# A change to a kernel

A Trainium2 kernel in raw Bass. Each change is traced through the code before it is run; then its result is given, and at the end why.

## The inputs

From the reference program:

~~~python
kernel_name = 'mk_gnn_preln_d4_gnn_r16_358d30'
~~~

The reference program's inputs, by name, type and shape:

~~~text
x: float32 [3125, 64]
src: int32 [100000]
dst: int32 [100000]
edge_attr_64: float32 [100000, 64]
L0_gnn_Ws: float32 [4, 64, 256]
L0_gnn_attn_l: float32 [4, 4, 64]
L0_gnn_attn_r: float32 [4, 4, 64]
L0_gnn_gat_bias: float32 [4, 256]
L0_gnn_h_bias: float32 [64]
L1_gnn_msg_W1: float32 [192, 128]
L1_gnn_msg_b1: float32 [128]
L1_gnn_msg_W2: float32 [128, 64]
L1_gnn_msg_b2: float32 [64]
L1_gnn_node_W1: float32 [128, 128]
L1_gnn_node_b1: float32 [128]
L1_gnn_node_W2: float32 [128, 64]
L1_gnn_node_b2: float32 [64]
L1_gnn_ln_scale: float32 [64]
L1_gnn_ln_offset: float32 [64]
L2_gnn_Wl: float32 [3, 64, 64]
L2_gnn_Wr: float32 [3, 64, 64]
L2_gnn_b: float32 [3, 64]
L2_gnn_gamma: float32 [3, 64]
L2_gnn_beta: float32 [3, 64]
L2_gnn_Wp: float32 [64, 192]
L2_gnn_bp: float32 [64]
L3_gnn_W: float32 [64, 64]
L3_gnn_b: float32 [64]
~~~

## The kernel

This version passes the check below. Parts that the changes do not touch are left out, as marked.

~~~python
from contextlib import ExitStack
import numpy as np
import concourse.bass as bass
from concourse import mybir
from concourse.alu_op_type import AluOpType as ALU
f32 = mybir.dt.float32
bf16 = mybir.dt.bfloat16
f16 = mybir.dt.float16
i32 = mybir.dt.int32
ACT = mybir.ActivationFunctionType
AX = mybir.AxisListType
N, E, D = 3125, 100000, 64
P = 125
T = N // P
GT = 5
NG = T // GT
ROWLEN = P
NROW = E // ROWLEN
HALF = NROW // 2
BLK = 4
NBLK = E // BLK
CH = 8
BPC = CH // BLK
WC = 4
WE = WC * CH
HEADS = 4
L0, L2 = 4, 3
HID = 128
KEYCAP = 4095
KEYMUL = 4096
FAR = -1.0e30
MAXG = E // CH + (E // P) // CH + 3 * T + 2
RBITS = 14
RMUL = 1 << RBITS
assert MAXG <= RMUL
AW = HEADS * (D + 1)
ROW0 = D + 1 + HEADS + 1
WIN = 784
WT, WP = 7, 112
ASL = 2
BANK = 512
EXACT = 2048
RING = 5
PASSES = L2 + 1
def build(nc, x_in, src_in, dst_in, attr_in, W0, al0, ar0, gb0, hb0, mW1, mb1, mW2, mb2, nW1, nb1,
          nW2, nb2, lnS, lnO, Wl2, Wr2, b2_, gam2, bet2, Wp2, bp2, W3, b3, out):
    ctx = ExitStack()
    with ctx:
        def sb(name, shape, dt=f32):
            return ctx.enter_context(nc.sbuf_tensor(name, shape, dt))
        def pb(name, shape):
            return ctx.enter_context(nc.psum_tensor(name, shape, f32))
        def sem(name):
            return ctx.enter_context(nc.semaphore(name))
        def dram(name, shape, dt=f32):
            return nc.dram_tensor(name, shape, dt, kind="Internal").ap()
# ... lines 57 to 60 left out
        runs_d = dram("runs_d", [NBLK, WE], i32)
        rec_d = dram("rec_d", [MAXG + WC, P, CH + BPC], i32)
        tab0_d = dram("tab0_d", [N + 1, ROW0])
        tab1_d = dram("tab1_d", [N + 1, D + 1])
# ... lines 65 to 86 left out
        def share(part, parts, shape, dt=f32):
            words = int(np.prod(shape)) if dt in (f32, i32) else (int(np.prod(shape)) + 1) // 2
            lo = at[part]
            at[part] = lo + words
            assert at[part] <= 26000, (part, at[part])
            v = arena[0:parts, lo:lo + words]
            v = v if dt == f32 else v.bitcast(dt)[:, 0:int(np.prod(shape))]
            names = ["a", "b", "c"][:len(shape)]
            if len(shape) > 1:
                v = v.rearrange(f"p ({' '.join(names)}) -> p {' '.join(names)}", **dict(zip(names, shape)))
            return v
# ... lines 98 to 121 left out
        blk_ix = sb("blk_ix", [P, T], i32)
        blks = sb("blks", [P, T, WC * BPC])
        nrounds = sb("nrounds", [1, 2], i32)
        ranges = sb("ranges", [1, T], i32)
# ... lines 126 to 138 left out
        y_ = y[:, :, :].rearrange("p t d -> p (t d)")
        idx = sb("idx", [P, 2, CH + BPC], i32)
        rows = sb("rows", [P, 2, CH, ROW0])
        zz = sb("zz", [P, CH + 1, HEADS])
# ... lines 143 to 155 left out
        spare = onehot.rearrange("p s w -> p (s w)")[:, 6 * L0 * 128:].bitcast(i32)
        recs = spare[:, 0:T * WC * (CH + BPC)].rearrange("p (t k c) -> p t k c", t=T, k=WC)
        raw_src = y_.bitcast(i32)[:, 0:T * WE].rearrange("p (t s) -> p t s", t=T)
        vmask = wide[:, 0:2 * T * WE].rearrange("p (k t s) -> p k t s", k=2, t=T)
# ... lines 160 to 177 left out
        OHC = NROW // T
# ... lines 179 to 204 left out
        lnSb = sb("lnSb", [P, D])
        lnOb = sb("lnOb", [P, D])
        wnat = sb("wnat", [D, 10, D])
        wT = sb("wT", [D, 10, D])
        bnc = sb("bnc", [D, 3, L2])
        bpb = sb("bpb", [P, D])
        b3b = sb("b3b", [P, D])
        W0s = sb("W0s", [128, L0, 2, D + 2 * HEADS])
        early = cat[0:D, :, :].rearrange("p t c -> p (t c)")
        alr = early[:, 0:2 * L0 * HEADS * D].rearrange("p (k l h d) -> p k l h d", k=2, l=L0, h=HEADS)
        W0k = early[:, 2 * L0 * HEADS * D:3 * L0 * HEADS * D].rearrange("p (l h d) -> p l h d", l=L0, h=HEADS)
        WL = sb("WL", [D, L0 + 1, 2 * HEADS])
        gbb = agg[:, :, :].rearrange("p t d -> p (t d)")[:, 0:L0 * HEADS * D]\
            .rearrange("p (l h d) -> p l h d", l=L0, h=HEADS)
        gbs = sb("gbs", [P, L0, D + 2 * HEADS])
        foldT = onehot.rearrange("p s w -> p (s w)")[0:D, 0:6 * L0 * 128].bitcast(f32).rearrange("p (k c) -> p k c", c=128)
        hbb = sb("hbb", [P, D])
        ps = pb("ps", [128, 8 * BANK])
        def bank(b, parts=128, n=1):
            return ps[0:parts, b * BANK:(b + n) * BANK]
        firsts_ps = bank(0, P, 2).rearrange("p (b c) -> p b c", b=2)[:, :, 0:HALF]
        acc_ps = bank(0, P)[:, 0:AW].rearrange("p (h d) -> p h d", h=HEADS)
        ctT_ps = bank(1, WP).bitcast(f16)[:, 0:WT * 128].rearrange("p (k c) -> p k c", k=WT)
        cnt_ps = bank(2, P, 2).rearrange("p (b c) -> p b c", b=2)[:, :, 0:WIN // 2]
        uT_ps = bank(4)[:, 0:256].rearrange("p (k c) -> p k c", k=2)[:, :, 0:P]
        hn_ps = bank(5, P)[:, 0:D + 2 * HEADS]
        foldT_ps = bank(4, D, 3).rearrange("p (k c) -> p k c", c=128)
        fold_ps = bank(7)[:, 0:3 * L0 * 2 * HEADS].rearrange("p (l k c) -> p l k c", l=L0, k=3)
        tr_ps = bank(0, 128, 2)[:, 0:GT * 128].rearrange("p (j c) -> p j c", j=GT)
        mmT_ps = bank(2, 128, 2)[:, 0:GT * 128].rearrange("p (j c) -> p j c", j=GT)
        mm_ps = mmT_ps[0:P]
        mm2_ps = bank(4, P, 2)[:, 0:GT * 128].rearrange("p (j c) -> p j c", j=GT)
        wT_ps = bank(0, D, 2)[:, 0:10 * D].rearrange("p (j c) -> p j c", j=10)
        atT_ps = [bank(q)[:, 0:P * CH // 2].rearrange("p (k c) -> p k c", k=CH // 2) for q in range(2)]
        hid_ps = [bank(4 + q)[:, 0:P * CH // 2].rearrange("p (k c) -> p k c", k=CH // 2) for q in range(2)]
        msg_ps = [bank(6 + q, P)[:, 0:D * CH // 2].rearrange("p (k c) -> p k c", k=CH // 2) for q in range(2)]
        hist_ps = bank(2, 64)[:, 0:64]
        allT_ps = ps[:, 0:N]
        tiles_ps = ps[:, 0:T * 128].rearrange("p (t c) -> p t c", t=T)
        tiles64_ps = ps[0:P, 0:T * D].rearrange("p (t c) -> p t c", t=T)
        s_first = sem("firsts_loaded")
        s_const = sem("constants_made")
        s_firstf = sem("firsts_cast")
        s_firstp = sem("firsts_in_psum")
        s_krow = sem("row_numbers_made")
        s_drows = sem("receiver_rows_landed")
        s_start = sem("starts_made")
        s_startst = sem("starts_stored")
        s_end = sem("ends_loaded")
        s_key = sem("keys_made")
        s_keyst = sem("keys_stored")
        s_keyb = sem("keys_spread")
        s_rank = sem("ranks_made")
        s_metast = sem("meta_scattered")
        s_meta = sem("meta_loaded")
        s_nch = sem("node_chunks_made")
        s_tmax = sem("tile_chunks_made")
        s_cs = sem("chunk_starts_made")
        s_perm = sem("perm_made")
        s_bix = sem("block_index_made")
        s_srcs = sem("senders_copied")
        s_runs = sem("senders_by_block_stored")
        s_raw = sem("senders_landed")
        s_recm = sem("records_made")
        s_recst = sem("records_stored")
        s_x = sem("x_gathered")
        s_w0 = sem("attention_weights_loaded")
        s_WL = sem("attention_vectors_folded")
        s_pad = sem("padding_rows_stored")
        s_var = sem("variance_made")
        s_std = sem("deviation_made")
        s_h = sem("normed_made")
        s_itr = sem("init_transposed")
        s_itrs = sem("init_transpose_copied")
        s_imm = sem("init_scores_made")
        s_tabr = sem("table_rows_made")
        s_tabst = sem("table_scattered")
        s_idx = [sem(f"index_loaded{i}") for i in range(2)]
        s_land = [sem(f"rows_landed{i}") for i in range(2)]
        s_rows = sem("rows_ready")
        s_free = sem("rows_free")
        s_z = sem("scores_ready")
        s_p = sem("probs_ready")
        s_u = sem("tile_sums_ready")
        s_uTp = sem("sums_transposed")
        s_uT = sem("sums_transpose_copied")
        s_hn = sem("new_rows_in_psum")
        s_foldTp = sem("fold_operands_transposed")
        s_foldT = sem("fold_transposes_copied")
        s_foldp = sem("folds_in_psum")
        s_fold = sem("folds_copied")
        s_gate = sem("gates_passed")
        s_w1 = sem("message_weights_loaded")
        s_w2 = sem("other_weights_loaded")
        s_wTp = sem("weights_transposed")
        s_wT = sem("weights_transpose_copied")
        s_tr = sem("group_transposed")
        s_trs = sem("group_transpose_copied")
        s_mm = sem("group_product_made")
        s_mms = sem("group_product_copied")
        s_mm2 = sem("group_second_product_made")
        s_mm2s = sem("group_second_product_used")
        s_bn = sem("features_centered")
        s_bns = sem("feature_deviation_made")
        s_scale = sem("feature_scale_made")
        s_hTall = sem("features_normed")
        s_tab1 = sem("message_table_made")
        s_tab2 = sem("sum_tables_made")
        s_land1 = [sem(f"message_rows_landed{i}") for i in range(2)]
        s_at = sem("edge_features_staged")
        s_atTp = sem("edge_features_transposed")
        s_atT = sem("edge_transpose_copied")
        s_pre = sem("node_parts_staged")
        s_hidp = sem("hidden_made")
        s_hid = sem("hidden_rectified")
        s_msg = sem("messages_made")
        s_oh = sem("one_hots_made")
        s_hist = sem("counts_made")
        s_histo = sem("counts_summed")
        s_histst = sem("counts_stored")
        s_deg = sem("counts_gathered")
        s_srcc = sem("senders_loaded")
        s_out = sem("output_ready")
        s_own = sem("tile_begun")
        s_ones = sem("one_hots_of_chunk_made")
        s_prod = sem("weighted_rows_made")
        s_proda = sem("last_slots_weighted")
        s_accp = sem("weighted_rows_summed")
        s_cnt = sem("window_counted")
        s_cntu = sem("one_hots_used")
        s_cb = sem("counts_copied")
        s_ctTp = sem("window_counts_transposed")
        s_ctT = sem("window_transpose_copied")
        s_cntst = sem("window_counts_stored")
        s_invd = sem("inverse_degrees_made")
        s_invst = sem("inverse_degrees_stored")
        s_invb = sem("inverse_degrees_spread")
        s_parts = sem("feature_parts_made")
        s_ring = [sem(f"counts_landed{i}") for i in range(RING)]
        s_ringf = sem("counts_tile_used")
        s_aggp = sem("sums_in_psum")
        s_aggT = sem("sums_copied")
        s_trall = sem("features_transposed_all")
        s_hTc = sem("features_transpose_kept")
        s_y = sem("layer_product_made")
        s_yc = sem("layer_product_kept")
        s_back = sem("features_back_by_node")
        s_backc = sem("new_table_rows_copied")
        s_xd = sem("layer_added_to_x")
        s_aggtr = sem("gathered_sums_transposed")
        s_outst = sem("output_stored")
        MAXC = MAXG - 1
        def wait_reg(eng, sem_, value):
            eng.wait_ge(sem_, value).then_inc(s_gate, 1)
        def is_dense(eng):
            return eng.value_load(dense_i[0:1, 0:1], min_val=0, max_val=1)
        def chunk_range(eng, t):
            both = eng.value_load(ranges[0:1, bass.ds(t, 1)], min_val=0, max_val=MAXC * RMUL + MAXC)
            return eng.snap(both // RMUL), eng.snap(both % RMUL)
        def chunk_count(eng):
            return eng.value_load(cs_i[0:1, T:T + 1], min_val=T + 1, max_val=MAXC)
        def round_count(eng):
            return eng.value_load(nrounds[0:1, 0:1], min_val=1, max_val=MAXC // WC + 1)
        def store_records(eng, rounds, odd):
            with eng.Fori(0, rounds) as r:
                wait_reg(eng, s_recm, r + 1)
                with eng.Fori(0, (T + 1 - odd) // 2) as t2:
                    t = t2 * 2 + odd
                    lo, hi = chunk_range(eng, t)
                    first = eng.snap(lo + r * WC)
                    left = eng.snap(hi - first)
                    at = eng.snap(first % MAXG)
                    rec = recs[:, bass.ds(t, 1), :, :].rearrange("p o k c -> p (o k) c")
                    for n in range(WC + 1):
                        with eng.If(left >= n if n == WC else (left <= 0 if n == 0 else left == n)):
                            if n == 0:
                                eng.sem_inc(s_recst, 16)
                            else:
                                eng.dma_start(rec_d[bass.ds(at, n)].rearrange("k p c -> p k c"), rec[:, 0:n, :])\
                                   .then_inc(s_recst, 16)
        block = ctx.enter_context(nc.Block())
        @block.sync
        def _(eng):
            with nc.allow_non_contiguous_dma("the receivers of every 125th edge, and node records"):
                eng.dma_start(firsts_i[:, :], dst_in.rearrange("(k m) -> m k", m=ROWLEN)[0:1, :])\
                   .then_inc(s_first, 16)
                for l in range(L0):
                    eng.dma_start(W0k[:, l, :, :], W0[l].rearrange("k (h d) -> k h d", h=HEADS)).then_inc(s_w0, 16)
                    for hh in range(2):
                        eng.dma_start(W0s[hh * D:(hh + 1) * D, l, :, 0:D],
                                      W0[l].rearrange("k (a b d) -> k b a d", a=2, b=2)[:, hh]).then_inc(s_w0, 16)
                eng.dma_start(alr[:, 0, :, :, :], al0.unsqueeze(0).to_broadcast([D, L0, HEADS, D])).then_inc(s_w0, 16)
                eng.dma_start(alr[:, 1, :, :, :], ar0.unsqueeze(0).to_broadcast([D, L0, HEADS, D])).then_inc(s_w0, 16)
                eng.dma_start(gbb[:, :, :, :], gb0.rearrange("l (h d) -> l h d", h=HEADS).unsqueeze(0)
                              .to_broadcast([P, L0, HEADS, D])).then_inc(s_w0, 16)
                eng.dma_start(hbb[:, :], hb0.unsqueeze(0).to_broadcast([P, D])).then_inc(s_w0, 16)
                eng.dma_start(W1b[:, :], mW1[D:2 * D, :]).then_inc(s_w1, 16)
                eng.dma_start(W1ca[0:D, :], mW1[2 * D:3 * D, :]).then_inc(s_w1, 16)
                eng.dma_start(W1ca[D:2 * D, :], mW1[0:D, :]).then_inc(s_w1, 16)
                eng.dma_start(W2s[:, :], mW2).then_inc(s_w1, 16)
                eng.dma_start(b1c[:, :], mb1.unsqueeze(1)).then_inc(s_w1, 16)
                eng.dma_start(b2b[:, :], mb2.unsqueeze(0).to_broadcast([P, D])).then_inc(s_w1, 16)
                eng.dma_start(nW1s[:, :], nW1).then_inc(s_w1, 16)
                eng.dma_start(nW2s[:, :], nW2).then_inc(s_w1, 16)
                eng.dma_start(nb1c[:, :], nb1.unsqueeze(1)).then_inc(s_w1, 16)
                eng.dma_start(nb2b[:, :], nb2.unsqueeze(0).to_broadcast([P, D])).then_inc(s_w1, 16)
                eng.dma_start(lnSb[:, :], lnS.unsqueeze(0).to_broadcast([P, D])).then_inc(s_w1, 16)
                eng.dma_start(lnOb[:, :], lnO.unsqueeze(0).to_broadcast([P, D])).then_inc(s_w1, 16)
                eng.dma_start(wnat[:, 0:3, :], Wl2.rearrange("l o k -> o l k")).then_inc(s_w2, 16)
                eng.dma_start(wnat[:, 3:6, :], Wr2.rearrange("l o k -> o l k")).then_inc(s_w2, 16)
                eng.dma_start(wnat[:, 6:9, :], Wp2.rearrange("o (l k) -> o l k", l=L2)).then_inc(s_w2, 16)
                eng.dma_start(wnat[:, 9, :], W3).then_inc(s_w2, 16)
                for k, v in enumerate((b2_, gam2, bet2)):
                    eng.dma_start(bnc[:, k, :], v.rearrange("l d -> d l")).then_inc(s_w2, 16)
                eng.dma_start(bpb[:, :], bp2.unsqueeze(0).to_broadcast([P, D])).then_inc(s_w2, 16)
                eng.dma_start(b3b[:, :], b3.unsqueeze(0).to_broadcast([P, D])).then_inc(s_w2, 16)
                eng.dma_start(srcs_i[:, :], src_in.rearrange("(p c) -> p c", p=P)).then_inc(s_srcc, 16)
                eng.wait_ge(s_start, 2)
                eng.dma_start(starts_d[0:N].rearrange("(p t) -> p t", t=T), start_i[:, :]).then_inc(s_startst, 16)
                eng.dma_start(starts_d[N:N + 1].unsqueeze(0), tail_end[:, :]).then_inc(s_startst, 16)
                eng.wait_ge(s_startst, 32)
                eng.dma_start(end_i[:, :], starts_d[1:N + 1].rearrange("(p t) -> p t", t=T)).then_inc(s_end, 16)
                eng.wait_ge(s_key, 1)
                eng.dma_start(keys_d.rearrange("(p t) -> p t", t=T), pf[5][:, :]).then_inc(s_keyst, 16)
                eng.wait_ge(s_keyst, 16)
                eng.dma_start(keys_b[:, :], keys_d.unsqueeze(0).to_broadcast([P, N])).then_inc(s_keyb, 16)
                eng.wait_ge(s_metast, 16 * T)
                eng.dma_start(meta[:, :, :], meta_d.rearrange("(t p) c -> p t c", p=P)).then_inc(s_meta, 16)
                eng.wait_ge(s_const, 1)
                eng.dma_start(tab0_d[N:N + 1, 0:D + 1], padrow[:, 0:D + 1]).then_inc(s_pad, 16)
                eng.dma_start(tab0_d[N:N + 1, D + 1:ROW0],
                              padrow[:, HID + 1:HID + 2 + HEADS]).then_inc(s_pad, 16)
                eng.dma_start(tab1_d[N:N + 1, :], padrow[:, 0:D + 1]).then_inc(s_pad, 16)
                eng.dma_start(tab2_d[N:N + 1, :], padrow[:, 0:D]).then_inc(s_pad, 16)
                eng.wait_ge(s_cs, 1)
                pairs = chunk_count(eng) // 2
                rounds = round_count(eng)
                store_records(eng, rounds, 0)
                wait_reg(eng, s_recst, rounds * 16 * T)
                def load_index(c, b):
                    eng.dma_start(idx[:, b, :], rec_d[bass.ds(c, 1)].rearrange("o p c -> (o p) c"))\
                       .then_inc(s_idx[b], 16)
                def relay_pass(k, landed, per_chunk):
                    with eng.Fori(0, pairs) as n:
                        following = eng.snap((n + 1) % pairs)
                        for b in range(2):
                            eng.wait_ge(landed[b], (k * pairs + n + 1) * 16 * per_chunk).then_inc(s_rows, 1)
                            load_index(following * 2 + b, b)
                for b in range(2):
                    load_index(b, b)
                with eng.Fori(0, L0) as layer:
                    relay_pass(layer, s_land, CH)
                relay_pass(0, s_land1, CH + BPC)
                eng.wait_ge(s_histo, 1)
                eng.dma_start(hist_d.rearrange("(a b) o -> a (b o)", b=64), hist[:, :]).then_inc(s_histst, 16)
                eng.wait_ge(s_invd, 1)
                eng.dma_start(invd_d.rearrange("(t p) -> p t", p=P), invd[:, :]).then_inc(s_invst, 16)
                eng.wait_ge(s_invst, 16)
                eng.dma_start(invd_b, invd_d.unsqueeze(0).to_broadcast([128, N])).then_inc(s_invb, 16)
                dense = is_dense(eng)
                with eng.If(dense == 0):
                    with eng.Fori(0, PASSES) as layer:
                        relay_pass(layer + L0, s_land, CH)
                    for b in range(2):
                        wait_reg(eng, s_idx[b], ((L0 + 1 + PASSES) * pairs + 1) * 16)
                for b in range(2):
                    wait_reg(eng, s_idx[b], ((L0 + 1) * pairs + 1) * 16)
                eng.wait_ge(s_outst, 16 * T)
        @block.gpsimd
        def _(eng):
            eng.memset(ident[:, :], 0.0)
            eng.memset(ones[:, :], 1.0)
            eng.memset(tail_end[:, :], E)
            eng.memset(padrow[:, 0:HID + 1], 0.0)
            eng.memset(padrow[:, HID + 1:HID + 1 + HEADS], FAR)
            eng.memset(padrow[:, HID + 1 + HEADS:HID + 2 + HEADS], -1.0)
            eng.memset(zeros16[:, :], 0.0)
            eng.iota(iota_w_i[:, :], pattern=[[1, WIN]], base=0, channel_multiplier=0)
            eng.memset(step3[:, 0:1], float(WC * BPC))
            eng.memset(step3[:, 1:3], float(-WE))
            eng.iota(iota_ei[:, :], pattern=[[1, WE]], base=0, channel_multiplier=0)
            eng.iota(nodeid_i[:, :], pattern=[[1, T]], base=0, channel_multiplier=T)
            eng.iota(iota8_i[:, :], pattern=[[1, CH]], base=0, channel_multiplier=0)
            eng.iota(iota64_i[:, :], pattern=[[1, 64]], base=0, channel_multiplier=0)
            eng.drain()
            eng.affine_select(out=ident[:, :], in_=ident[:, :], compare_op=ALU.not_equal, fill=1.0,
                              base=0, pattern=[[-1, 128]], channel_multiplier=1)
            eng.drain()
            eng.tensor_copy(ident16[:, :], ident[:, :])
            eng.tensor_copy(iota_w[:, :], iota_w_i[:, :])
            eng.drain().then_inc(s_const, 1)
            eng.wait_ge(s_krow, 1)
            dst_rows = dst_in.rearrange("(k m) -> k m", m=ROWLEN)
            for t in range(T):
                eng.indirect_dma_start(out=drows[:, t, :], out_offset=None, in_=dst_rows,
                                       in_offset=bass.IndirectOffsetOnAxis(ap=krow_i[:, t:t + 1], axis=0))\
                   .then_inc(s_drows, 16)
            eng.wait_ge(s_rank, 1)
            for t in range(T):
                eng.indirect_dma_start(out=meta_d, out_offset=bass.IndirectOffsetOnAxis(ap=rank_i[:, t:t + 1], axis=0),
                                       in_=meta_o[:, t, :], in_offset=None).then_inc(s_metast, 16)
            eng.wait_ge(s_nch, 1)
            eng.partition_all_reduce(tmax[:, :], nch_f[:, :], P, bass.bass_isa.ReduceOp.max)
            eng.partition_all_reduce(dmax[:, 1:2], dmax[:, 0:1], P, bass.bass_isa.ReduceOp.max)
            eng.drain().then_inc(s_tmax, 1)
            eng.wait_ge(s_perm, 1)
            for t in range(T):
                eng.indirect_dma_start(out=x[:, t, :], out_offset=None, in_=x_in,
                                       in_offset=bass.IndirectOffsetOnAxis(ap=perm[:, t:t + 1], axis=0))\
                   .then_inc(s_x, 16)
            eng.wait_ge(s_cs, 1)
            pairs = chunk_count(eng) // 2
            eng.wait_ge(s_runs, 16)
            rounds = round_count(eng)
            with eng.Fori(0, rounds) as r:
                wait_reg(eng, s_bix, r + 1)
                for t in range(T):
                    eng.indirect_dma_start(out=raw_src[:, t, :], out_offset=None, in_=runs_d,
                                           in_offset=bass.IndirectOffsetOnAxis(ap=blk_ix[:, t:t + 1], axis=0))\
                       .then_inc(s_raw, 16)
            def scatter_tiles(table, width, tiles):
                for t in tiles:
                    eng.indirect_dma_start(out=table, out_offset=bass.IndirectOffsetOnAxis(ap=perm[:, t:t + 1], axis=0),
                                           in_=tab[:, t, 0:width], in_offset=None).then_inc(s_tabst, 16)
            def scatter_table(table, width, k):
                scatter_tiles(table, width, range(T))
                wait_reg(eng, s_tabst, (k + 1) * 16 * T)
            attr_blocks = attr_in.rearrange("(k m) d -> k (m d)", m=BLK)
            def gather_pass(k, table, width, landed, edges=False):
                with eng.Fori(0, pairs) as n:
                    for b in range(2):
                        eng.wait_ge(s_idx[b], (k * pairs + n + 1) * 16)
                        wait_reg(eng, s_free, (k * pairs + n) * 2 + b + 1)
                        for s in range(CH):
                            eng.indirect_dma_start(out=rows[:, b, s, 0:width], out_offset=None, in_=table,
                                                   in_offset=bass.IndirectOffsetOnAxis(ap=idx[:, b, s:s + 1], axis=0))\
                               .then_inc(landed[b], 16)
                        for j in range(BPC if edges else 0):
                            eng.indirect_dma_start(out=attr[:, b, j * BLK:(j + 1) * BLK, :].rearrange("p s d -> p (s d)"),
                                                   out_offset=None, in_=attr_blocks,
                                                   in_offset=bass.IndirectOffsetOnAxis(ap=idx[:, b, CH + j:CH + j + 1], axis=0))\
                               .then_inc(landed[b], 16)
            eng.wait_ge(s_pad, 64)
            with eng.Fori(0, L0) as layer:
                with eng.If(layer > 0):
                    for b in range(2):
                        wait_reg(eng, s_land[b], layer * pairs * 16 * CH)
                wait_reg(eng, s_tabr, layer * T + (T - 1))
                scatter_tiles(tab0_d, ROW0, range(T - 1))
                wait_reg(eng, s_tabr, (layer + 1) * T)
                scatter_tiles(tab0_d, ROW0, [T - 1])
                wait_reg(eng, s_tabst, (layer + 1) * 16 * T)
                gather_pass(layer, tab0_d, ROW0, s_land)
            eng.wait_ge(s_h, 2)
            scatter_table(tab1_d, D + 1, L0)
            gather_pass(L0, tab1_d, D + 1, s_land1, edges=True)
            eng.wait_ge(s_histst, 16)
            for t in range(T):
                eng.indirect_dma_start(out=odeg[:, t:t + 1], out_offset=None, in_=hist_d,
                                       in_offset=bass.IndirectOffsetOnAxis(ap=perm[:, t:t + 1], axis=0)).then_inc(s_deg, 16)
            dense = is_dense(eng)
            with eng.If(dense == 1):
                eng.wait_ge(s_cntst, 16 * (L0 * T + 1))
                eng.wait_ge(s_invd, 1)
                with eng.Fori(0, PASSES) as layer:
                    for t in range(T):
                        b = t % RING
                        wait_reg(eng, s_ringf, layer * T + (t + 1))
                        eng.indirect_dma_start(out=cring[:, b, :], out_offset=None, in_=cnt_d,
                                               in_offset=bass.IndirectOffsetOnAxis(ap=perm[:, t:t + 1], axis=0))\
                           .then_inc(s_ring[b], 16)
            with eng.If(dense == 0):
                with eng.Fori(0, PASSES) as layer:
                    wait_reg(eng, s_tab2, layer + 1)
                    scatter_table(tab2_d, D, layer + (L0 + 1))
                    gather_pass(layer + (L0 + 1), tab2_d, D, s_land)
            eng.wait_ge(s_out, 1)
            for t in range(T):
                eng.indirect_dma_start(out=out, out_offset=bass.IndirectOffsetOnAxis(ap=perm[:, t:t + 1], axis=0),
                                       in_=x[:, t, :], in_offset=None).then_inc(s_outst, 16)
            eng.wait_ge(s_outst, 16 * T)
        @block.scalar
        def _(eng):
            def deviations(k):
                eng.wait_ge(s_var, k)
                eng.activation(std[:, :], stat[:, :], ACT.Sqrt).then_inc(s_std, 1)
            with nc.allow_non_contiguous_dma("overlapping rows"):
                eng.dma_start(srcs_d[0:E], src_in).then_inc(s_srcs, 16)
                eng.dma_start(srcs_d[E:E + WE], src_in[0:WE]).then_inc(s_srcs, 16)
                eng.wait_ge(s_srcs, 32)
                eng.dma_start(runs_d, bass.AP(tensor=srcs_d.tensor, offset=0, ap=[[BLK, NBLK], [1, WE]]))\
                   .then_inc(s_runs, 16)
            deviations(1)
            for g in range(NG):
                j = slice(g * GT, (g + 1) * GT)
                eng.wait_ge(s_itr, g + 1)
                eng.activation(tr5[0:D, :, :], tr_ps[0:D, :, 0:P], ACT.Copy).then_inc(s_itrs, 1)
                eng.wait_ge(s_imm, g + 1)
                eng.activation(tab[:, j, D + 1:D + 1 + HEADS], mm_ps[:, :, 0:HEADS], ACT.Copy)
                eng.activation(er[:, j, :], mm_ps[:, :, HEADS:2 * HEADS], ACT.Copy)
                eng.drain().then_inc(s_tabr, GT)
            store_records(eng, round_count(eng), 1)
            eng.wait_ge(s_foldTp, 1)
            for k in range(2):
                eng.activation(foldT[:, k::3, :], foldT_ps[:, k::3, :], ACT.Copy)
            eng.activation(foldT[:, 2::3, 0:P], foldT_ps[:, 2::3, 0:P], ACT.Copy).then_inc(s_foldT, 1)
            eng.wait_ge(s_foldp, 1)
            for k in range(2):
                eng.activation(W0s[:, :, k, D:], fold_ps[:, :, k, :], ACT.Copy)
            eng.activation(gbs[:, :, D:], fold_ps[0:P, :, 2, :], ACT.Copy)
            eng.drain().then_inc(s_fold, 1)
            def exp_chunk(layer, t, c):
                eng.wait_ge(s_z, layer * chunks + c + 1)
                eng.activation(pe[:, :, :], pz[:, :, :], ACT.Exp)
                eng.drain().then_inc(s_p, 1)
                eng.wait_ge(s_accp, c + (layer * chunks + layer * T + t + 1))
                for s in range(CH - ASL, CH):
                    for hh in range(HEADS):
                        last = eng.activation(prod[:, s, hh, :],
                                              rows[:, bass.ds(c % 2, 1), s, 0:D + 1].rearrange("p o c -> p (o c)"),
                                              ACT.Copy, scale=pe[:, s, hh:hh + 1])
                last.then_inc(s_proda, 1)
            def tile_rest(layer, t):
                done = layer * T + t + 1
                eng.wait_ge(s_hn, done)
                eng.activation(tab[:, bass.ds(t, 1), 0:D].rearrange("p o d -> p (o d)"), hn_ps[:, 0:D], ACT.Copy)
                eng.activation(tab[:, bass.ds(t, 1), D + 1:D + 1 + HEADS].rearrange("p o d -> p (o d)"),
# ... lines 632 to 642 left out
            chunks = chunk_count(eng)
            with eng.Fori(0, L0) as layer:
                with eng.Fori(0, T) as t:
                    lo, hi = chunk_range(eng, t)
                    done = layer * T + t + 1
                    exp_chunk(layer, t, lo)
                    with eng.If(t > 0):
                        tile_rest(layer, eng.snap((t + (T - 1)) % T))
                    with eng.Fori(lo + 1, hi) as c:
                        exp_chunk(layer, t, c)
                    eng.wait_ge(s_cnt, done)
# ... lines 654 to 668 left out
            def stage_features(c):
                eng.wait_ge(s_rows, chunks * L0 + c + 1)
                eng.activation(at_s[:, :, 0:D], attr[:, bass.ds(c % 2, 1), :, :].rearrange("p o s d -> p (o s) d"),
                               ACT.Copy)
                eng.activation(at_s[:, :, D:2 * D], rows[:, bass.ds(c % 2, 1), :, 0:D].rearrange("p o s d -> p (o s) d"),
                               ACT.Copy).then_inc(s_at, 1)
                for q in range(2):
                    eng.wait_ge(s_atTp, c * 2 + q + 1)
                    eng.activation(atT[:, q, :, :], atT_ps[q], ACT.Copy).then_inc(s_atT, 1)
            def rectify_hidden(c):
                for q in range(2):
                    eng.wait_ge(s_pre, c * 2 + q + 1)
                    eng.activation(hidT[:, q, :, :], hidB[:, q, :, :], ACT.Relu).then_inc(s_hid, 1)
            stage_features(0)
            with eng.Fori(0, chunks) as c:
                rectify_hidden(c)
                with eng.If(c + 1 < chunks):
                    stage_features(c + 1)
            eng.wait_ge(s_w1, 16 * 12)
# ... lines 688 to 697 left out
            def gathered_sums(k):
                with eng.If(dense == 0):
                    eng.wait_ge(s_aggtr, k)
                    eng.activation(aggT[0:D, :].rearrange("p (t n) -> p t n", n=P), tiles_ps[0:D, :, 0:P], ACT.Copy)\
                       .then_inc(s_aggT, 1)
            with eng.Fori(0, L2) as layer:
                gathered_sums(layer + 1)
                eng.wait_ge(s_y, layer + 1)
# ... lines 706 to 719 left out
        def _(eng):
# ... lines 721 to 768 left out
            def tile_rest(layer, t):
                done = layer * T + t + 1
                wait_reg(eng, s_uT, done)
                wl = W0s[:, bass.ds(layer, 1), :, :].rearrange("p o k d -> p (o k) d")
                eng.matmul(hn_ps, uT[:, 0, :], wl[:, 0, :], start=True, stop=False)
                eng.matmul(hn_ps, uT[:, 1, :], wl[:, 1, :], start=False, stop=False)
                eng.matmul(hn_ps, ident[0:P, 0:P], gbs[:, bass.ds(layer, 1), :].rearrange("p o d -> p (o d)"),
                           start=False, stop=True).then_inc(s_hn, 1)
                wait_reg(eng, s_cb, done + 1)
                for k in range(WT):
                    last = eng.transpose(ctT_ps[:, k, 0:P], cb[:, k * WP:(k + 1) * WP], ident16[0:P, 0:P])
                last.then_inc(s_ctTp, 1)
            with eng.Fori(0, L0) as layer:
                with eng.Fori(0, T) as t:
                    done = layer * T + t + 1
                    lo, hi = chunk_range(eng, t)
# ... lines 785 to 788 left out
                    for b in range(2):
                        eng.matmul(cnt_ps[:, b, :], ident16[0:P, 0:P], zeros16[:, 0:WIN // 2], start=True, stop=False,
                                   skip_group_check=True)
                    with eng.If(t > 0):
                        tile_rest(layer, eng.snap((t + (T - 1)) % T))
                    with eng.Fori(lo, hi) as c:
                        sum_chunk(layer * chunks + c)
                    for b in range(2):
# ... lines 797 to 825 left out
            def transpose_features_of_edges(c):
                wait_reg(eng, s_at, c + 1)
                for q in range(2):
                    for k in range(CH // 2):
                        last = eng.transpose(atT_ps[q][:, k, :], at_s[:, q * (CH // 2) + k, :], ident[0:P, 0:P])
                    last.then_inc(s_atTp, 1)
            def messages_of_chunk(c):
                for q in range(2):
                    wait_reg(eng, s_atT, c * 2 + q + 1)
                    eng.matmul(hid_ps[q], W1ca[:, :], atT[:, q, :, :], start=True, stop=True).then_inc(s_hidp, 1)
                for q in range(2):
                    wait_reg(eng, s_hid, c * 2 + q + 1)
                    for k in range(CH // 2):
                        last = eng.matmul(msg_ps[q][:, k, :], hidT[:, q, k, :], W2s[:, :], start=True, stop=True)
                    last.then_inc(s_msg, 1)
            eng.matmul(hist_ps, zeros16[:, 0:64], zeros16[:, 0:64], start=True, stop=False, skip_group_check=True)
            transpose_features_of_edges(0)
            with eng.Fori(0, chunks) as c:
                messages_of_chunk(c)
                with eng.If(c + 1 < chunks):
                    transpose_features_of_edges(c + 1)
                with eng.If(c < T):
                    wait_reg(eng, s_oh, c + 1)
                    for k in range(OHC):
# ... lines 850 to 871 left out
            def transpose_features(k):
                eng.wait_ge(s_h, 2 + k)
                for t in range(T):
                    last = eng.transpose(tiles_ps[0:D, t, 0:P], h[:, t, :], ident[0:P, 0:P])
                last.then_inc(s_trall, 1)
                eng.wait_ge(s_hTc, k)
            def sums(k):
                with eng.If(dense == 1):
                    wait_reg(eng, s_parts, k + 1)
                    for g in range(0, N, BANK):
                        w = min(BANK, N - g)
                        eng.matmul(allT_ps[:, g:g + w], hp12[:, 0, :], zeros16[:, 0:w], start=True, stop=False,
                                   skip_group_check=True)
                    with eng.Fori(0, T // RING) as r:
                        for b in range(RING):
                            wait_reg(eng, s_ring[b], (k * (T // RING) + r + 1) * 16)
# ... lines 888 to 898 left out
                    last.then_inc(s_aggp, 1)
                with eng.If(dense == 0):
                    wait_reg(eng, s_parts, k + 1)
                    for t in range(T):
# ... lines 903 to 905 left out
            transpose_features(1)
            with eng.Fori(0, L2) as layer:
                sums(layer)
                for g in range(0, N, BANK):
# ... lines 910 to 929 left out
        def _(eng):
            V = nc.vector
# ... lines 932 to 1033 left out
            V.drain().then_inc(s_bix, 1)
            V.sem_inc(s_cs, 1)
            chunks = chunk_count(eng)
            eng.wait_ge(s_w0, 16 * (3 * L0 + 4))
# ... lines 1038 to 1047 left out
            def normed(k, inp, outp, relu):
# ... lines 1049 to 1064 left out
                if relu:
                    V.tensor_scalar(outp[:, :, :], sq[:, :, :], 0.0, None, ALU.max)
                else:
                    V.tensor_copy(outp[:, :, :], sq[:, :, :])
                V.drain()
# ... lines 1070 to 1074 left out
            V.drain().then_inc(s_h, 1)
            with eng.Fori(0, round_count(eng)) as r:
                V.tensor_tensor(blks[:, :, :], edge_cur[:, :, 0:1].to_broadcast([P, T, WC * BPC]),
                                iota8[:, :].unsqueeze(1).to_broadcast([P, T, WC * BPC]), ALU.add)
                V.tensor_tensor(vmask[:, 0], iota_e[:, :].unsqueeze(1).to_broadcast([P, T, WE]),
                                edge_cur[:, :, 1:2].to_broadcast([P, T, WE]), ALU.is_ge)
# ... lines 1081 to 1087 left out
                V.drain()
                with eng.If(r > 0):
                    wait_reg(eng, s_recst, r * 16 * T)
                V.tensor_scalar(recs[:, :, :, 0:CH], vmask[:, 1].rearrange("p t (k s) -> p t k s", k=WC), float(N), None, ALU.add)
                V.tensor_scalar(recs[:, :, :, CH:CH + BPC], blks[:, :, :].rearrange("p t (k s) -> p t k s", k=WC),
                                float(NBLK - 1), None, ALU.min)
                V.tensor_tensor(edge_cur[:, :, :], edge_cur[:, :, :], step3[:, :].unsqueeze(1).to_broadcast([P, T, 3]), ALU.add)
                V.drain().then_inc(s_recm, 1)
                V.tensor_scalar(blk_ix[:, :], edge_cur[:, :, 0], float(NBLK - 1), None, ALU.min)
                V.drain().then_inc(s_bix, 1)
            V.sem_inc(s_free, 2)
            V.sem_inc(s_cntu, 1)
            V.sem_inc(s_cb, 1)
            V.sem_inc(s_cntst, 16)
            with eng.Fori(0, L0) as layer:
                wait_reg(eng, s_tabr, (layer + 1) * T)
                with eng.Fori(0, T) as t:
# ... lines 1105 to 1114 left out
                    with eng.Fori(lo, hi) as c:
                        eng.wait_ge(s_rows, layer * chunks + c + 1)
                        R = rows[:, bass.ds(c % 2, 1), :, :].rearrange("p o s c -> p (o s) c")
                        V.tensor_tensor(zz[:, 0:CH, :], R[:, :, D + 1:D + 1 + HEADS],
# ... lines 1119 to 1174 left out
            V.drain().then_inc(s_tab1, 1)
            V.sem_inc(s_hist, 1)
            V.tensor_copy(hilo[:, :, :], hilo_i[:, :, :])
            V.drain()
            with eng.Fori(0, T) as t:
                lo, hi = chunk_range(eng, t)
                V.memset(macc[:, :], 0.0)
                BT = BnT[:, bass.ds(t, 1), :].to_broadcast([128, CH // 2, P])
                with eng.Fori(lo, hi) as c:
                    wait_reg(eng, s_rows, chunks * L0 + c + 1)
                    V.tensor_copy(real[:, :], rows[:, bass.ds(c % 2, 1), :, D].rearrange("p o s -> p (o s)"))
                    V.drain()
# ... lines 1187 to 1201 left out
                    V.drain()
                    with eng.If(c < T):
                        share_ = eng.snap(c % T)
                        eng.wait_ge(s_hist, share_ + 1)
# ... lines 1206 to 1214 left out
            V.drain().then_inc(s_histo, 1)
            V.sem_inc(s_tab1, 1)
            for g in range(NG):
                j = slice(g * GT, (g + 1) * GT)
# ... lines 1219 to 1234 left out
            V.drain().then_inc(s_h, 1)
            V.sem_inc(s_tab2, 1)
            V.reciprocal(invd[:, :], stat[:, :]).then_inc(s_invd, 1)
            V.tensor_copy(iw[:, 0:D], ident[0:D, 0:D])
# ... lines 1239 to 1241 left out
            def sum_pass(k):
                with eng.Fori(0, T) as t:
                    lo, hi = chunk_range(eng, t)
                    V.memset(macc[:, :], 0.0)
                    with eng.Fori(lo, hi) as c:
                        eng.wait_ge(s_rows, chunks * k + c + 1)
                        R = rows[:, bass.ds(c % 2, 1), :, :].rearrange("p o s c -> p (o s) c")
                        V.tensor_reduce(msum[:, :], R[:, :, 0:D].rearrange("p s d -> p d s"), AX.X, ALU.add)\
# ... lines 1250 to 1255 left out
            dense = is_dense(eng)
            V.sem_inc(s_ringf, RING)
            def sums(k, scaled):
                with eng.If(dense == 1):
                    V.tensor_copy(hp12[:, :, 0:D], tab[:, :, 0:D])
                    V.drain()
# ... lines 1262 to 1268 left out
                    if scaled:
                        V.tensor_tensor(aggT, allT_ps, invd_b, ALU.mult).then_inc(s_aggT, 1)
                    else:
                        V.tensor_copy(aggT, allT_ps).then_inc(s_aggT, 1)
                with eng.If(dense == 0):
                    V.memset(aggT[D:2 * D, :], 0.0)
                    sum_pass(k + (L0 + 1))
# ... lines 1276 to 1279 left out
            eng.wait_ge(s_invb, 16)
            with eng.Fori(0, L2) as layer:
                for k in range(2):
                    V.tensor_copy(wst[k * D:(k + 1) * D, 0, :], wT[:, bass.ds(layer, 1), :].rearrange("p o d -> p (o d)"))
# ... lines 1284 to 1308 left out
                V.drain()
                with eng.If(layer < L2 - 1):
                    V.sem_inc(s_tab2, 1)
            normed(5, x, h, True)
            for k in range(2):
# ... lines 1314 to 1337 left out
_INS = ['x', 'src', 'dst', 'edge_attr_64', 'L0_gnn_Ws', 'L0_gnn_attn_l', 'L0_gnn_attn_r', 'L0_gnn_gat_bias',
# ... lines 1339 to 1341 left out
def kernel(**inputs):
# ... lines 1343 to 1346 left out
    for name in _INS:
        a = np.ascontiguousarray(inputs[name])
        arrays[f"in_{name}_dram"] = a
        args.append(nc.dram_tensor(f"in_{name}_dram", a.shape, mybir.dt.from_np(a.dtype), kind="ExternalInput").ap())
    args.append(nc.dram_tensor("out_0_dram", [N, D], f32, kind="ExternalOutput").ap())
# ... lines 1352 to 1355 left out
~~~

## The check

Each version is built for the chip and then run in the instruction-level simulator with its race detector on. The run must end, and the outputs must be finite and agree with the reference within bounds. A version can fail by a data race, a semaphore race, a deadlock, NaN or inf, wrong values, a read of memory that it has not written, or a refusal by the build. The simulator fills memory that was never written with NaN and refuses most reads of bytes that still belong to an earlier tile.

## Change 1, to the kernel above

~~~diff
--- before.py
+++ after.py
@@ -448,7 +448,7 @@
                     with eng.Fori(0, pairs) as n:
                         following = eng.snap((n + 1) % pairs)
                         for b in range(2):
-                            eng.wait_ge(landed[b], (k * pairs + n + 1) * 16 * per_chunk).then_inc(s_rows, 1)
+                            eng.wait_ge(landed[b], (n + 1) * 16 * per_chunk).then_inc(s_rows, 1)
                             load_index(following * 2 + b, b)
                 for b in range(2):
                     load_index(b, b)
@@ -544,11 +544,12 @@
                                                    out_offset=None, in_=attr_blocks,
                                                    in_offset=bass.IndirectOffsetOnAxis(ap=idx[:, b, CH + j:CH + j + 1], axis=0))\
                                .then_inc(landed[b], 16)
+                wait_reg(eng, s_rows, (k + 1) * (pairs * 2))
+                count = 16 * (CH + (BPC if edges else 0))
+                with eng.Fori(0, pairs) as n:
+                    eng.inc_swdge_sem(landed, [count, count], mode="sub")
             eng.wait_ge(s_pad, 64)
             with eng.Fori(0, L0) as layer:
-                with eng.If(layer > 0):
-                    for b in range(2):
-                        wait_reg(eng, s_land[b], layer * pairs * 16 * CH)
                 wait_reg(eng, s_tabr, layer * T + (T - 1))
                 scatter_tiles(tab0_d, ROW0, range(T - 1))
                 wait_reg(eng, s_tabr, (layer + 1) * T)
~~~

### Trace

1. The diff, hunk by hunk.
 - `relay_pass` (sync): the threshold on `landed[b]` drops from `(k * pairs + n + 1) * 16 * per_chunk` to `(n + 1) * 16 * per_chunk`. It touches `s_land`, `s_land1` and `s_rows`.
 - `gather_pass` (gpsimd): after the pair loop come a wait for `s_rows >= (k + 1) * (pairs * 2)` and `pairs` trips of `eng.inc_swdge_sem(landed, [count, count], mode="sub")`.
 - gpsimd layer loop: the `layer > 0` waits on `s_land[b]` go.

2. Amounts. `CH` is 8, so a plain chunk adds 8 x 16 = 128 to `landed[b]`, and `count` is 16 x 8 = 128. `BPC` comes from CH = 8 and BLK = 4, so it is 2; an edge chunk adds 10 x 16 = 160, and `count` is 160. Each buffer gets one chunk per pair, and `pairs` subtractions remove exactly one pass. With pairs = 400 as an example, 51200 goes up and 51200 comes off. The amounts balance.

3. Does the new `s_rows` threshold match its producer? Sync adds 1 per buffer, so 2 x pairs per pass. Passes are numbered k = 0..3, 4 for edges, then 5 onward if `dense == 0`, and all feed the one `s_rows`. After k = 0 the count is 2 x pairs, after k = 4 it is 10 x pairs. The gpsimd wait is satisfiable and follows the last sync wait of pass k.

4. Removed waits: before the layer 1 scatter into `tab0_d`, the old code waited for all gathers of layer 0 to land. Now gpsimd has passed `s_rows >= 2 * pairs` at the end of `gather_pass(0)`. In pass 0 `s_land` starts at 0, so each sync wait of 128, 256, ..., 128 x pairs is met only by real landings. For that pass the removed wait is covered. The cover depends on those sync waits being honest in each pass.

5. Are they honest in pass 1? At the end of pass 0, sync at n = pairs-1, b = 0 passes `landed[0] >= 128 * pairs` and issues `load_index(0, 0)`. At b = 1 it passes `landed[1] >= 128 * pairs`, adds the last 1 to `s_rows`, and issues `load_index(1, 1)`. The outer Fori then enters relay pass 1, whose first instruction is the wait `landed[0] >= 128`. Is there anything between that waits for gpsimd? The lines `with eng.Fori(0, L0) as layer: relay_pass(layer, s_land, CH)` hold no wait on a subtraction. `landed[0]` still holds 128 x pairs until gpsimd has seen `s_rows`, gone through its gate and run the subtraction loop.

6. Both orders, therefore, are open.
 - Sync first: the leftover 128 x pairs meets a wait meant for the first chunk of layer 1. `s_rows` becomes 2 x pairs + 1 with nothing gathered. The trips for n = 1, 2 can pass likewise while the subtractions proceed.
 - gpsimd first: `landed[0]` reaches 0 and the wait holds for the real gather.
 The subtraction comes after the `s_rows` increment that sync performs just before going on, so sync has a head start of one DMA issue against a cross-engine wait plus a subtraction. The same wait can be met by old or new increments, and the decrement is unordered with it.

7. Consequences of an early pass. `load_index(2, 0)` may overwrite `idx[:, 0, :]` before gpsimd has gathered chunk 0 of layer 1, and nothing orders it with the preceding `load_index(0, 0)`. The Trainium skill's DMA page states that two DMAs on one queue are not ordered without the completion semaphore. Vector also waits for `s_rows >= layer * chunks + c + 1` and would read old `rows`. These are data faults, but all follow from the wait passing early.

8. Could pass k = 4 escape? It uses `s_land1`, zero until then, with one relay pass, so no later wait meets its leftovers. The layers 0 to 3 sharing `s_land` precede it, so this does not help.

9. Do gathers of the next pass mix with the subtraction? They are issued later by gpsimd, and the old increments have all landed by step 4. Addition and subtraction commute, so the sum is sound. Whether the builder accepts `inc_swdge_sem` with mode "sub" on these semaphores is not settled by the printed lines, nor does the Trainium skill say.

10. Weighing: the decrement unordered with sync's first wait of layer 1 exists on every schedule and is met at the first pass boundary. The `idx` and `rows` data races come downstream of it, and a hang from misplaced counts would be later still. The forecast is a semaphore race, with a data race as the nearest alternative.

Verdict before the run: it fails with a semaphore race (chance of passing: 6 in 100).

### Result

The version failed with a data race.

~~~text
RaceCondition: Single-core race (core 0)
WRITE(idx) without proper synchronization with prior op WRITE(idx) that updates index_loaded0 to 960, but this WRITE only waited on index_loaded0 >= 944. Both are SDMA packets (numbered per (queue, engine) ring, over the whole run, in the order their producers registered them): prior is packets on HWDGE queue of SP (qSPDynamicHW) engines 0,1,2,3,4 (#187 on engine 0); current is packets on HWDGE queue of SP (qSPDynamicHW) engines 0,1,2,3,4 (#189 on engine 0): same ring (engine 0), but no packet from #187 up to (not including) #189 carries DMB or WB, and a bit on the later packet itself orders n [cut]
Prior Instruction I-283 :  SP DMACopy out=[dt.int32@idx_set:[[20, 125], [1, 10]], R64[SP_bcreg0_lo:SP_bcreg0_hi]] in=[dt.int32@rec_d_set:R[SP_tmp_281][[10, 125], [1, 10]], R64[SP_bcreg0_lo:SP_bcreg0_hi]] queue=qSPDynamicHW mode=Copy oob_is_err=True cce_op=AluOpType.bypass single_packet=False ant_dge_precooked=True  update:S[index_loaded0]+=16
Current Instruction I-283 :  SP DMACopy out=[dt.int32@idx_set:[[20, 125], [1, 10]], R64[SP_bcreg0_lo:SP_bcreg0_hi]] in=[dt.int32@rec_d_set:R[SP_tmp_281][[10, 125], [1, 10]], R64[SP_bcreg0_lo:SP_bcreg0_hi]] queue=qSPDynamicHW mode=Copy oob_is_err=True cce_op=AluOpType.bypass single_packet=False ant_dge_precooked=True  update:S[index_loaded0]+=16
~~~

## Trying a fix

Steps 5 to 7 found this fault. The 60th load of `idx[:, 0, :]` sets `index_loaded0` to 960; the 61st is ordered only after 944, the 59th. The message is cut after its note on barrier bits. Likely `pairs` is 59, making these loads the last of pass 0 and first of pass 1. Sync must learn of the finished subtraction.

~~~diff
--- before.py
+++ after.py
@@ -283,4 +283,5 @@
         s_land = [sem(f"rows_landed{i}") for i in range(2)]
         s_rows = sem("rows_ready")
+        s_cleared = sem("landings_cleared")
         s_free = sem("rows_free")
         s_z = sem("scores_ready")
@@ -451,9 +452,10 @@
                             eng.wait_ge(landed[b], (n + 1) * 16 * per_chunk).then_inc(s_rows, 1)
                             load_index(following * 2 + b, b)
+                    wait_reg(eng, s_cleared, k + 1)
                 for b in range(2):
                     load_index(b, b)
                 with eng.Fori(0, L0) as layer:
                     relay_pass(layer, s_land, CH)
-                relay_pass(0, s_land1, CH + BPC)
+                relay_pass(L0, s_land1, CH + BPC)
                 eng.wait_ge(s_histo, 1)
                 eng.dma_start(hist_d.rearrange("(a b) o -> a (b o)", b=64), hist[:, :]).then_inc(s_histst, 16)
@@ -465,5 +467,5 @@
                 with eng.If(dense == 0):
                     with eng.Fori(0, PASSES) as layer:
-                        relay_pass(layer + L0, s_land, CH)
+                        relay_pass(layer + (L0 + 1), s_land, CH)
                     for b in range(2):
                         wait_reg(eng, s_idx[b], ((L0 + 1 + PASSES) * pairs + 1) * 16)
@@ -549,4 +551,5 @@
                 with eng.Fori(0, pairs) as n:
                     eng.inc_swdge_sem(landed, [count, count], mode="sub")
+                eng.drain().then_inc(s_cleared, 1)
             eng.wait_ge(s_pad, 64)
             with eng.Fori(0, L0) as layer:
~~~

Sync now ends each relay pass only after gpsimd has subtracted, drained and signalled, so the first wait of the next pass sees an empty `landed[0]`. The pass numbers 0 to 3, 4 and 5 onward match on both sides, and gpsimd needs nothing from sync after the last `s_rows` increment, so no cycle arises. The remaining risk is whether `drain` orders `inc_swdge_sem`, and whether the subtraction has a fault of its own that the race hid. Chance of passing: 77 in 100.

The patched version passed the check.

The run confirms that the race is gone; the patched version was not run on a chip. The patch cures the fault and keeps the per-pass counts. It holds sync at every pass boundary, and the waits after the `s_land1` pass and after the last `s_land` pass protect no later count. No run tested the drain or the renumbered calls alone.

## Why change 1 failed

The rule that decides the case is that one ring does not order a write after an earlier write; here, where the message finds no barrier bit between the two loads, a wait for the full completion count does, made by sync itself or reached through another engine's wait. It stands in the message and in the Trainium skill's DMA page. Before the change, the `k * pairs` term made each wait of sync imply a gather that had itself waited for the last index load. After it, the count left over from pass 0 could meet the first wait of pass 1, so the next index load could be issued with no such gather behind it. A chip could be harmed: `idx` may mix records, and gathers may use the wrong ones.

The trace in hindsight. Steps 5 to 7 reached the mechanism, down to the pair of index loads. Step 10 went wrong in its ranking. It called the `idx` race "downstream" and took it, without a check, that the semaphore fault would be the one reported.

The printed code shows what a met wait permits: `.then_inc(s_rows, 1)` and then, immediately, a DMA write to `idx[:, b, :]`, whose last writer no honest wait covers. Step 7 had already found that unordered pair; it needed only to be carried through to the forecast. That the checker raises this memory pair first is known from the message, which shows no semaphore race.

Step 4's statement that the removed wait is covered holds for pass 0, as it says. In the patched version `s_cleared` extends that cover to the later passes. Step 9 left open whether the builder takes the "sub" mode; the first run, which was built and reached the simulator, already settles that it does.

To carry over. When cumulative thresholds are replaced by per-pass counts that another engine subtracts, check that the waiter cannot reach its next wait on that semaphore before the subtraction. Then name the first memory access that the stale wait lets through, since that pair may be what is reported.
